# A change to a kernel

A Trainium2 kernel in Tile for eight cores. Each change is traced through the code before it is run; then its result is given, and at the end why.

## The inputs

From the reference program:

~~~python
kernel_name = 'mk_adaln_d2_jaxref_r8_a4f2d6'
~~~

The reference program's inputs, by name, type and shape, before any split over the cores:

~~~text
L0_attn_q: bfloat16 [8, 512, 128]
L0_attn_wq: bfloat16 [128, 128]
L0_attn_wk: bfloat16 [128, 128]
L0_attn_wv: bfloat16 [128, 128]
L0_attn_wo: bfloat16 [128, 128]
L0_ffn_uzman_embeddings: bfloat16 [8, 128]
L0_ffn_W1: bfloat16 [8, 128, 512]
L0_ffn_b1: bfloat16 [8, 512]
L0_ffn_W2: bfloat16 [8, 512, 128]
L0_ffn_b2: bfloat16 [8, 128]
L0_ffn_onbellek_durumu: bfloat16 [8]
L0_c: bfloat16 [8, 128]
L0_wmod: bfloat16 [128, 768]
L1_attn_W_qkv: bfloat16 [384, 128]
L1_ffn_W1: bfloat16 [8, 128, 512]
L1_ffn_b1: bfloat16 [8, 512]
L1_ffn_W2: bfloat16 [8, 512, 128]
L1_ffn_b2: bfloat16 [8, 128]
L1_ffn_Wr: bfloat16 [128, 8]
L1_ffn_br: bfloat16 [8]
L1_c: bfloat16 [8, 128]
L1_wmod: bfloat16 [128, 768]
~~~

## The kernel

This version passes the check below.

~~~python
import concourse.bass as bass
import concourse.tile as tile
from concourse import mybir
from concourse.masks import make_identity
F32 = mybir.dt.float32
BF = mybir.dt.bfloat16
FR = mybir.dt.float32r
AF = mybir.ActivationFunctionType
OP = mybir.AluOpType
AX = mybir.AxisListType
ALL = ("core_a", "core_b", "hbm")
BIG = 1.0e30
def input_shard_spec():
    return {
        "L0_attn_q": (ALL, None, None),
        "L0_c": (ALL, None),
        "L1_c": (ALL, None),
    }
def kernel(tc, ins, outs):
    nc = tc.nc
    V, S, G, T = nc.vector, nc.scalar, nc.gpsimd, nc.tensor
    with (
        tc.sbuf_pool(name="const", bufs=1) as cp,
        tc.sbuf_pool(name="work", bufs=2) as wp,
        tc.sbuf_pool(name="att", bufs=4) as ap,
        tc.sbuf_pool(name="hid", bufs=6) as hp,
        tc.psum_pool(name="pbig", bufs=4) as pbig,
        tc.psum_pool(name="pmid", bufs=2) as pmid,
        tc.psum_pool(name="psml", bufs=2) as psml,
    ):
        def big(shape, dt=F32):
            return pbig.tile(shape, dt, tag="b", name="pb_")
        def mid(shape, dt=F32):
            return pmid.tile(shape, dt, tag="b", name="pm_")
        def sml(shape, dt=F32):
            return psml.tile(shape, dt, tag="b", name="ps_")
        every = cp.tile([128, 2, 8, 256], BF, name="every")
        mine = cp.tile([128, 2, 256], BF, name="mine")
        with tc.manual_schedule():
            cT = [cp.tile([128, 1], BF, name=f"cT{l}") for l in range(2)]
            x0 = cp.tile([128, 4, 128], BF, name="x0")
            wmod = [cp.tile([128, 768], BF, name=f"wmod{l}") for l in range(2)]
            wA = [cp.tile([128, 128], BF, name=f"wA{i}") for i in range(4)]
            W1 = [cp.tile([128, 8, 512], BF, name=f"W1_{l}") for l in range(2)]
            W2 = [cp.tile([128, 8, 4, 128], BF, name=f"W2_{l}") for l in range(2)]
            b1sb = [cp.tile([8, 512], BF, name=f"b1sb{l}") for l in range(2)]
            b2sb = [cp.tile([8, 128], BF, name=f"b2sb{l}") for l in range(2)]
            emb = cp.tile([8, 128], BF, name="emb")
            onb = cp.tile([128, 8], BF, name="onb")
            brb = cp.tile([128, 8], BF, name="brb")
            wr = cp.tile([128, 8], BF, name="wr")
            wB = cp.tile([128, 3, 128], BF, name="wB")
            def ld(out, in_):
                nc.sync.dma_start(out=out, in_=in_)
            def load_w(l, hh):
                es = slice(4 * hh, 4 * hh + 4)
                ld(W2[l][:, es], ins[f"L{l}_ffn_W2"][es].rearrange("e (p c) d -> p e c d", c=4))
                ld(W1[l][:, es, :], ins[f"L{l}_ffn_W1"][es].rearrange("e d h -> d e h"))
            ld(cT[0][:], ins["L0_c"][:, :].rearrange("a k -> k a"))
            ld(x0[:], ins["L0_attn_q"][0].rearrange("(p j) d -> p j d", j=4))
            ld(wmod[0][:], ins["L0_wmod"][:, :])
            for i, n in enumerate(["wq", "wk", "wv", "wo"]):
                ld(wA[i][:], ins["L0_attn_" + n][:, :])
            ld(emb[:], ins["L0_ffn_uzman_embeddings"][:, :])
            ld(b1sb[0][:], ins["L0_ffn_b1"][:, :])
            ld(b2sb[0][:], ins["L0_ffn_b2"][:, :])
            ld(onb[:], ins["L0_ffn_onbellek_durumu"][:].unsqueeze(0).to_broadcast([128, 8]))
            load_w(0, 0)
            load_w(0, 1)
            ld(cT[1][:], ins["L1_c"][:, :].rearrange("a k -> k a"))
            ld(wmod[1][:], ins["L1_wmod"][:, :])
            ld(wB[:], ins["L1_attn_W_qkv"].rearrange("(i e) d -> e i d", i=3))
            ld(b1sb[1][:], ins["L1_ffn_b1"][:, :])
            ld(b2sb[1][:], ins["L1_ffn_b2"][:, :])
            ld(brb[:], ins["L1_ffn_br"][:].unsqueeze(0).to_broadcast([128, 8]))
            ld(wr[:], ins["L1_ffn_Wr"][:, :])
            load_w(1, 0)
            load_w(1, 1)
            onesb = cp.tile([128, 128], BF, name="onesb")
            V.memset(onesb[:], 1.0)
            fillsrc = cp.tile([128, 512], BF, name="fillsrc")
            V.memset(fillsrc[:], 0.0)
            eps = cp.tile([128, 1], F32, name="eps")
            V.memset(eps[:], 1e-5)
            dum = cp.tile([128, 1], F32, name="dum")
            S.preload_act_table_set("natural_log_exp_and_others")
            onesr = cp.tile([128, 128], FR, name="onesr")
            V.tensor_copy(onesr[:], onesb[:])
            mone = cp.tile([128, 1], F32, name="mone")
            V.memset(mone[:], -1.0)
            mhalf = cp.tile([128, 4], F32, name="mhalf")
            V.memset(mhalf[:], -0.5)
            half = cp.tile([128, 4], F32, name="half")
            V.memset(half[:], 0.5)
            idf = cp.tile([128, 128], F32, name="idf")
            make_identity(nc, idf[:])
            idb = cp.tile([128, 128], BF, name="idb")
            V.tensor_copy(idb[:], idf[:])
            mod = [None, None]
            def mod_exp(l):
                e1 = cp.tile([128, 1], F32, name=f"e1m{l}")
                S.activation(e1[:], cT[l][:], AF.Exp, scale=-1.0)
                return e1
            def mod_sl_pool(l, e1):
                sf = cp.tile([128, 1], F32, name=f"sf{l}")
                sl = cp.tile([128, 2], BF, name=f"sl{l}")
                G.tensor_scalar(e1[:], e1[:], 1.0, None, OP.add)
                G.tensor_tensor(e1[:], e1[:], mone[:], OP.pow)
                G.tensor_tensor(sf[:], cT[l][:], e1[:], OP.mult)
                G.tensor_copy(sl[:, 0:1], sf[:])
                G.tensor_tensor(sl[:, 1:2], sf[:], sl[:, 0:1], OP.subtract)
                return sl
            def mod_mm(l, sl):
                pm = sml([128, 6, 2])
                for i in range(6):
                    T.matmul(pm[:, i, :], wmod[l][:, i * 128:(i + 1) * 128], sl[:], start=True, stop=True)
                m = cp.tile([128, 6], F32, name=f"mod{l}")
                V.tensor_reduce(m[:], pm[:], AX.X, OP.add)
                V.tensor_scalar(m[:, 1:6:3], m[:, 1:6:3], 1.0, None, OP.add)
                mod[l] = [m, None]
            def mod_g(l):
                m = mod[l][0]
                s2 = cp.tile([128, 2], F32, name=f"s2_{l}")
                gab = cp.tile([128, 2], F32, name=f"gab_{l}")
                g = m[:, 2:6:3]
                V.tensor_scalar(s2[:], g, 0.0, -0.5, OP.is_ge, OP.add)
                V.scalar_tensor_tensor(gab[:], g, -1.0, g, OP.mult, OP.max)
                V.tensor_scalar(gab[:], gab[:], 2.0, 0.5, OP.mult, OP.max)
                V.tensor_tensor(gab[:], gab[:], s2[:], OP.mult)
                mod[l][1] = gab
            def stats(x, mv, j):
                st = ap.tile([128, 6], F32, name="st")
                V.bn_stats(st[:], x[:, j, :])
                V.bn_aggr(mv[:, j, :], st[:])
            def rstd_act(mv, rs, js):
                lnv = wp.tile([128, 4], F32, name="lnv")
                S.activation(lnv[:, js], mv[:, js, 1], AF.Ln, bias=eps[:])
                S.activation(rs[:, js], lnv[:, js], AF.Exp, scale=-0.5)
            def rstd_pool(mv, rs, js):
                G.tensor_scalar(rs[:, js], mv[:, js, 1], 1e-5, None, OP.add)
                G.tensor_tensor(rs[:, js], rs[:, js], mhalf[:, js], OP.pow)
            def xnorm_v(xn, x, mv, rs, j):
                V.tensor_scalar(xn[:, j, :], x[:, j, :], mv[:, j, 0:1], rs[:, j:j + 1], OP.subtract, OP.mult)
            def xnorm_s(xn, x, rs, nmr, j):
                S.activation(xn[:, j, :], x[:, j, :], AF.Identity, bias=nmr[:, j:j + 1], scale=rs[:, j:j + 1])
            def nmr_(mv, rs, nmr, js):
                V.scalar_tensor_tensor(nmr[:, js], mv[:, js, 0], -1.0, rs[:, js], OP.mult, OP.mult)
            def lnset(nm):
                return (wp.tile([128, 4, 2], F32, name=nm + "mv"), wp.tile([128, 4], F32, name=nm + "rs"),
                        wp.tile([128, 4], F32, name=nm + "nmr"))
            def prep_b1(l):
                pb = sml([128, 4, 8], BF)
                for c in range(4):
                    T.transpose(pb[:, c, :], b1sb[l][:].rearrange("e (p c) -> e c p", c=4)[:, c, :], idb[0:8, 0:8])
                t = cp.tile([128, 4, 8], F32, name=f"b1T{l}")
                V.tensor_copy(t[:], pb[:])
                return t
            b2g, W2g = [None, None], [None, None]
            def prep_gb(l, eng, pg=None):
                if pg is None:
                    dg = cp.tile([128, 128], FR, name=f"dg{l}")
                    V.tensor_scalar(dg[:], idf[:], mod[l][1][:, 1:2], None, OP.mult)
                    pg = sml([128, 128])
                    T.matmul(pg[:], onesr[:], dg[:], start=True, stop=True)
                gbb = cp.tile([128, 128], BF, name=f"gbb{l}")
                (S.copy if eng == "s" else V.tensor_copy)(gbb[:], pg[:])
                b2g[l] = cp.tile([8, 128], F32 if l else FR, name=f"b2g{l}")
                W2g[l] = cp.tile([128, 8, 4, 128], BF, name=f"W2g{l}")
                G.tensor_tensor(b2g[l][:], b2sb[l][:], gbb[0:8, :], OP.mult)
                return gbb
            def w2scale(l, gbb, es):
                for e in es:
                    G.tensor_tensor(W2g[l][:, e], W2[l][:, e], gbb[:].unsqueeze(1).to_broadcast([128, 4, 128]), OP.mult)
            def prep_router0():
                embf = cp.tile([8, 2, 128], F32, name="embf")
                G.tensor_copy(embf[:, 0, :], emb[:])
                esq = cp.tile([8, 128], F32, name="esq")
                en = cp.tile([8, 1], F32, name="en")
                G.tensor_tensor(esq[:], embf[:, 0, :], embf[:, 0, :], OP.mult)
                V.tensor_reduce(en[:], esq[:], AX.X, OP.add)
                G.tensor_tensor(en[:], en[:], half[0:8, 0:1], OP.pow)
                G.tensor_scalar(en[:], en[:], 1e-8, None, OP.add)
                G.tensor_tensor(en[:], en[:], mone[0:8, :], OP.pow)
                G.tensor_scalar(embf[:, 1, :], embf[:, 0, :], en[:], None, OP.mult)
                onb01 = cp.tile([128, 8], F32, name="onb01")
                G.tensor_scalar(onb01[:], onb[:], 0.1, None, OP.mult)
                return embf, onb01
            def prep_router0b(embf):
                pe = sml([128, 2, 8])
                for k in range(2):
                    T.transpose(pe[:, k, :], embf[:, k, :], idf[0:8, 0:8])
                rw0 = cp.tile([128, 16], F32, name="rw0")
                V.tensor_copy(rw0[:], pe[:].rearrange("p a b -> p (a b)"))
                return rw0
            mv, rs, nmr = lnset("a0")
            def fill(t, n):
                for _ in range(n):
                    T.matmul(t, onesb[:], fillsrc[:, 0:t.free_size()], start=True, stop=True)
            warm = sml([128, 512])
            fill(warm[:], 9)
            e1 = mod_exp(0)
            sf0 = cp.tile([128, 1], F32, name="sf0")
            sl = cp.tile([128, 2], BF, name="sl0")
            st = [ap.tile([128, 6], F32, name="st") for _ in range(4)]
            V.bn_stats(st[0][:], x0[:, 0, :])
            V.tensor_scalar(e1[:], e1[:], 1.0, None, OP.add)
            V.bn_stats(st[1][:], x0[:, 1, :])
            V.reciprocal(e1[:], e1[:])
            V.bn_stats(st[2][:], x0[:, 2, :])
            V.tensor_tensor(sf0[:], cT[0][:], e1[:], OP.mult)
            V.bn_stats(st[3][:], x0[:, 3, :])
            V.tensor_copy(sl[:, 0:1], sf0[:])
            V.bn_aggr(mv[:, 0, :], st[0][:])
            V.tensor_tensor(sl[:, 1:2], sf0[:], sl[:, 0:1], OP.subtract)
            for j in range(1, 4):
                V.bn_aggr(mv[:, j, :], st[j][:])
            rstd_act(mv, rs, slice(0, 4))
            pa = sml([128, 128])
            T.matmul(pa[:], wA[0][:], wA[1][:], start=True, stop=True)
            mod_mm(0, sl)
            m0 = mod[0][0]
            warm = mid([128, 512])
            fill(warm[:], 4)
            nmr_(mv, rs, nmr, slice(0, 4))
            xn = wp.tile([128, 4, 128], F32, name="xnf")
            for j in (0, 1):
                xnorm_v(xn, x0, mv, rs, j)
            xnorm_s(xn, x0, rs, nmr, 2)
            xnorm_s(xn, x0, rs, nmr, 3)
            mod_g(0)
            gab0 = mod[0][1]
            A0 = cp.tile([128, 128], FR, name="A0")
            S.activation(A0[:], pa[:], AF.Copy, scale=8.0 ** -0.5)
            wog = cp.tile([128, 128], F32, name="wog")
            dg0 = cp.tile([128, 128], FR, name="dg0")
            hT = wp.tile([128, 512], FR, name="hT0")
            pts = []
            for h in range(2):
                pt = mid([128, 2, 128])
                for jj in range(2):
                    T.transpose(pt[:, jj, :], xn[:, 2 * h + jj, :], idf[:])
                src = pt[:].rearrange("d j p -> d (j p)")
                dst = hT[:, 256 * h:256 * h + 256]
                if h == 0:
                    V.tensor_scalar(dst, src, m0[:, 1:2], m0[:, 0:1], OP.mult, OP.add)
                else:
                    S.activation(dst, src, AF.Identity, bias=m0[:, 0:1], scale=m0[:, 1:2])
            S.activation(wog[:], wA[3][:], AF.Copy, scale=gab0[:, 0:1])
            pv = sml([128, 128], BF)
            T.transpose(pv[:], wA[2][:], idb[:])
            wvT0 = cp.tile([128, 128], FR, name="wvT0")
            V.tensor_copy(wvT0[:], pv[:])
            GT = wp.tile([128, 512], FR, name="GT0")
            hTq = hT[:].rearrange("d (j p) -> d p j", j=4)
            pgs = []
            for q in range(2):
                pg = mid([128, 256])
                T.matmul(pg[:], A0[:], hTq[:, 64 * q:64 * q + 64, :], start=True, stop=True)
                pgs.append(pg)
            S.copy(GT[:, 0:256], pgs[0][:])
            V.tensor_copy(GT[:, 256:512], pgs[1][:])
            V.tensor_scalar(dg0[:], idf[:], gab0[:, 1:2], None, OP.mult)
            pS = []
            def score0(i):
                t = big([128, 512])
                T.matmul(t[:], GT[:, 128 * i:128 * i + 128], hT[:], start=True, stop=True)
                pS.append(t)
            pw = sml([128, 128])
            T.transpose(pw[:], wog[:], idf[:])
            woT = cp.tile([128, 128], F32, name="woT")
            S.copy(woT[:], pw[:])
            pv = mid([128, 4, 128])
            fill(pv[:].rearrange("p a b -> p (a b)"), 2)
            for k in range(2):
                T.matmul(pv[:, k, :], hT[:, k * 128:(k + 1) * 128], wvT0[:], start=True, stop=True)
            score0(0)
            score0(1)
            pgb = sml([128, 128])
            T.matmul(pgb[:], onesr[:], dg0[:], start=True, stop=True)
            gbb0 = prep_gb(0, "s", pgb)
            for k in range(2, 4):
                T.matmul(pv[:, k, :], hT[:, k * 128:(k + 1) * 128], wvT0[:], start=True, stop=True)
            score0(2)
            V0 = wp.tile([128, 4, 128], FR, name="V0")
            P = [None] * 4
            wj = [None] * 4
            Z = [None] * 4
            def soft0(i):
                nm = ap.tile([128, 1], F32, name="nm")
                V.tensor_reduce(nm[:], pS[i][:], AX.X, OP.max, negate=True)
                P[i] = ap.tile([128, 512], FR, name="P0")
                sm = ap.tile([128, 1], F32, name="sm")
                S.activation(P[i][:], pS[i][:], AF.Exp, bias=nm[:], accum_out=sm[:])
                return sm
            def wscale(i, sm):
                rc = ap.tile([128, 1], F32, name="rc")
                V.reciprocal(rc[:], sm[:])
                wj[i] = ap.tile([128, 128], FR, name="wj")
                V.tensor_scalar(wj[i][:], woT[:], rc[:], None, OP.mult)
            def zmat(i, eng):
                pz = mid([128, 4, 128])
                fill(pz[:].rearrange("p a b -> p (a b)"), eng)
                for k in range(4):
                    T.matmul(pz[:, k, :], P[i][:, k * 128:(k + 1) * 128], wj[i][:], start=True, stop=True)
                return pz
            Zt = [wp.tile([128, 4, 2, 128], FR, name="Z") for _ in range(2)]
            def zev(i, pz, eng):
                dst = Zt[i // 2][:, :, i % 2, :]
                if eng == "s":
                    S.copy(dst, pz[:])
                else:
                    V.tensor_copy(dst, pz[:])
            x1 = wp.tile([128, 4, 128], F32, name="x1")
            mvb, rsb, nmrb = lnset("b0")
            def ymat(h):
                py = sml([128, 2, 128])
                for k in range(4):
                    T.matmul(py[:], V0[:, k, :], Zt[h][:, k], start=(k == 0), stop=(k == 3))
                return py
            def x1make(h, py):
                st = [ap.tile([128, 6], F32, name="st") for _ in range(2)]
                for jj in range(2):
                    V.tensor_tensor(x1[:, 2 * h + jj, :], py[:, jj, :], x0[:, 2 * h + jj, :], OP.add)
                for jj in range(2):
                    V.bn_stats(st[jj][:], x1[:, 2 * h + jj, :])
                for jj in range(2):
                    V.bn_aggr(mvb[:, 2 * h + jj, :], st[jj][:])
            s0 = soft0(0)
            S.copy(V0[:], pv[:])
            s1 = soft0(1)
            w2scale(0, gbb0, range(0, 3))
            wscale(0, s0)
            score0(3)
            z0 = zmat(0, 2)
            s2 = soft0(2)
            zev(0, z0, "s")
            wscale(1, s1)
            z1 = zmat(1, 2)
            s3 = soft0(3)
            zev(1, z1, "s")
            wscale(2, s2)
            z2 = zmat(2, 2)
            b1T = [prep_b1(0)]
            wscale(3, s3)
            y0 = ymat(0)
            zev(2, z2, "s")
            z3 = zmat(3, 0)
            x1make(0, y0)
            zev(3, z3, "s")
            lo, hi = slice(0, 2), slice(2, 4)
            rstd_act(mvb, rsb, lo)
            wf = mid([128, 512])
            fill(wf[:], 3)
            y1 = ymat(1)
            e1_1 = mod_exp(1)
            S.preload_act_table_set("gelu_and_others")
            embf, onb01 = prep_router0()
            wf = mid([128, 512])
            fill(wf[:], 1)
            xnb = wp.tile([128, 4, 128], F32, name="xnf")
            xnorm_v(xnb, x1, mvb, rsb, 0)
            xnorm_v(xnb, x1, mvb, rsb, 1)
            x1make(1, y1)
            rstd_pool(mvb, rsb, hi)
            sl1 = mod_sl_pool(1, e1_1)
            w2scale(0, gbb0, range(3, 5))
            def moe_T(l, xn, h, hT, hF, engs):
                m = mod[l][0]
                pt = sml([128, 2, 128])
                for jj in range(2):
                    T.transpose(pt[:, jj, :], xn[:, 2 * h + jj, :], idf[:])
                src = pt[:].rearrange("d j p -> d (j p)")
                c = slice(256 * h, 256 * h + 256)
                V.tensor_scalar(hT[:, c], src, m[:, 4:5], m[:, 3:4], OP.mult, OP.add)
                if l == 0:
                    V.tensor_scalar(hF[:, c], src, m[:, 4:5], m[:, 3:4], OP.mult, OP.add)
                else:
                    S.activation(hF[:, c], src, AF.Identity, bias=m[:, 3:4], scale=m[:, 4:5])
            def up(l, e, hid, hT, h, plan):
                if h is None:
                    for c in range(4):
                        ph = big([128, 512])
                        T.matmul(ph[:], W1[l][:, e].rearrange("d (p c) -> d c p", c=4)[:, c, :], hT[:], start=True, stop=True)
                        act(l, e, c, hid[:, c, :], ph[:], plan[c])
                else:
                    tk = slice(256 * h, 256 * h + 256)
                    for cc in range(2):
                        ph = big([128, 2, 256])
                        for c in range(2):
                            T.matmul(ph[:, c, :], W1[l][:, e].rearrange("d (p c) -> d c p", c=4)[:, 2 * cc + c, :], hT[:, tk], start=True, stop=True)
                        for c in range(2):
                            act(l, e, 2 * cc + c, hid[:, 2 * cc + c, tk], ph[:, c, :], plan[2 * cc + c])
            def act(l, e, c, dst, src, eng):
                b = b1T[l][:, c, e:e + 1]
                if eng == "s":
                    S.activation(dst, src, AF.Gelu if l == 0 else AF.Relu, bias=b)
                else:
                    V.tensor_scalar(dst, src, b, 0.0, OP.add, OP.max)
            def down(l, e, hid, js):
                po = mid([128, len(js), 128])
                for n, j in enumerate(js):
                    for c in range(4):
                        T.matmul(po[:, n, :], hid[:, c, j * 128:(j + 1) * 128], W2g[l][:, e, c, :], start=(c == 0), stop=(c == 3))
                return po
            L1 = {}
            def prep_L1_a(sl1):
                mod_mm(1, sl1)
                mod_g(1)
            def prep_L1_b1():
                L1["dg"] = cp.tile([128, 128], FR, name="dg1")
                V.tensor_scalar(L1["dg"][:], idf[:], mod[1][1][:, 1:2], None, OP.mult)
                L1["wvg"] = cp.tile([128, 128], BF, name="wvg")
                V.tensor_scalar(L1["wvg"][:], wB[:, 2, :], mod[1][1][:, 0:1], None, OP.mult)
            def prep_L1_b2():
                pg = sml([128, 128])
                T.matmul(pg[:], onesr[:], L1["dg"][:], start=True, stop=True)
                pa = sml([128, 128])
                T.matmul(pa[:], wB[:, 0, :], wB[:, 1, :], start=True, stop=True)
                gbb1 = prep_gb(1, "v", pg)
                L1["A"] = cp.tile([128, 128], BF, name="A1")
                V.tensor_scalar(L1["A"][:], pa[:], 128.0 ** -0.5, None, OP.mult)
                return gbb1
            def prep_L1_b3():
                pv = sml([128, 128], BF)
                T.transpose(pv[:], L1["wvg"][:], idb[:])
                L1["wvT"] = cp.tile([128, 128], BF, name="wvT1")
                V.tensor_copy(L1["wvT"][:], pv[:])
                b1T.append(prep_b1(1))
                rb = cp.tile([128, 4, 8], BF, name="rb")
                V.tensor_scalar(rb[:], b1T[1][:], 0.0, None, OP.max)
                L1["rb"] = rb
            def prep_L1_c():
                L1["rw"] = cp.tile([128, 8], F32, name="rw1")
                G.tensor_copy(L1["rw"][:], wr[:])
                L1["br"] = cp.tile([128, 8], F32, name="brf")
                G.tensor_copy(L1["br"][:], brb[:])
                L1["Va"] = wp.tile([128, 4, 136], BF, name="V1")
                G.memset(L1["Va"][:, :, 128:130], 1.0)
            def prep_cd1():
                pc = sml([128, 8])
                for e in range(8):
                    for c in range(4):
                        T.matmul(pc[:, e:e + 1], W2g[1][:, e, c, :], L1["rb"][:, c, e:e + 1], start=(c == 0), stop=(c == 3))
                cT_ = cp.tile([128, 8], F32, name="cT_")
                S.copy(cT_[:], pc[:])
                pc2 = sml([8, 128])
                T.transpose(pc2[:], cT_[:], idf[:])
                L1["pc2"] = pc2
                L1["cE"] = cp.tile([8, 128], F32, name="cE")
            def prep_cd2():
                S.copy(L1["cE"][:], L1["pc2"][:])
                cS = cp.tile([8, 128], F32, name="cS")
                G.tensor_tensor(cS[:], L1["cE"][:], b2g[1][:], OP.add)
                L1["cS"] = cS
            def prep_cd3():
                onesf8 = cp.tile([8, 8], F32, name="onesf8")
                G.memset(onesf8[:], 1.0)
                pc3 = sml([8, 128])
                T.matmul(pc3[:], onesf8[:], L1["cS"][:], start=True, stop=True)
                L1["Cd"] = cp.tile([8, 128], FR, name="Cd")
                V.tensor_tensor(L1["Cd"][:], pc3[:], L1["cE"][:], OP.subtract)
            hTm = wp.tile([128, 512], BF, name="hTm")
            hF = wp.tile([128, 512], F32, name="hF")
            moe_T(0, xnb, 0, hTm, hF, None)
            hids = {}
            for e in range(3):
                hids[e] = hp.tile([128, 4, 512], BF, name="hid")
            up(0, 0, hids[0], hTm, 0, "ssss")
            for j in (2, 3):
                xnorm_v(xnb, x1, mvb, rsb, j)
            up(0, 1, hids[1], hTm, 0, "ssss")
            moe_T(0, xnb, 1, hTm, hF, None)
            rw0 = prep_router0b(embf)
            up(0, 0, hids[0], hTm, 1, "ssss")
            b8 = [128, 4, 8]
            sq = wp.tile([128, 512], BF, name="sq")
            V.tensor_tensor(sq[:], hF[:], hF[:], OP.mult)
            pr = sml([128, 4, 32])
            for j in range(4):
                T.matmul(pr[:, j, 0:16], hF[:, j * 128:(j + 1) * 128], rw0[:], start=True, stop=True)
            pn = sml([128, 4])
            for j in range(4):
                T.matmul(pn[:, j:j + 1], sq[:, j * 128:(j + 1) * 128], onesb[:, 0:1], start=True, stop=True)
            up(0, 1, hids[1], hTm, 1, "ssss")
            nq = wp.tile([128, 4], F32, name="nq")
            V.tensor_copy(nq[:], pn[:])
            G.tensor_tensor(nq[:], nq[:], half[:], OP.pow)
            r = wp.tile([128, 4, 16], F32, name="r")
            V.tensor_copy(r[:], pr[:, :, 0:16])
            prep_L1_a(sl1)
            w2scale(0, gbb0, range(5, 8))
            mn = wp.tile([128, 4], F32, name="mn")
            V.tensor_reduce(mn[:], r[:, :, 0:8], AX.X, OP.min)
            sc = wp.tile(b8, F32, name="sc")
            tmp = wp.tile(b8, F32, name="tmp")
            V.tensor_scalar(nq[:], nq[:], 1e-8, None, OP.add)
            V.tensor_tensor(tmp[:], r[:, :, 0:8], mn[:].unsqueeze(2).to_broadcast(b8), OP.is_equal)
            V.reciprocal(nq[:], nq[:])
            prep_L1_b1()
            V.tensor_tensor(sc[:], r[:, :, 8:16], nq[:].unsqueeze(2).to_broadcast(b8), OP.mult)
            V.tensor_tensor(sc[:], sc[:], onb01[:].unsqueeze(1).to_broadcast(b8), OP.add)
            V.scalar_tensor_tensor(sc[:], tmp[:], -BIG, sc[:], OP.mult, OP.add)
            m1 = wp.tile([128, 4], F32, name="m1")
            V.tensor_reduce(m1[:], sc[:], AX.X, OP.max)
            e1 = wp.tile(b8, F32, name="e1")
            V.tensor_tensor(e1[:], sc[:], m1[:].unsqueeze(2).to_broadcast(b8), OP.is_equal)
            V.scalar_tensor_tensor(sc[:], e1[:], -BIG, sc[:], OP.mult, OP.add)
            m2 = wp.tile([128, 4], F32, name="m2")
            V.tensor_reduce(m2[:], sc[:], AX.X, OP.max)
            e2 = wp.tile(b8, F32, name="e2")
            V.tensor_tensor(m1[:], m1[:], m2[:], OP.subtract)
            V.tensor_tensor(e2[:], sc[:], m2[:].unsqueeze(2).to_broadcast(b8), OP.is_equal)
            w1 = wp.tile([128, 4], F32, name="w1")
            up(0, 2, hids[2], hTm, None, "ssss")
            S.activation(w1[:], m1[:], AF.Tanh, scale=0.5)
            po0 = down(0, 0, hids[0], [0, 1, 2, 3])
            po1 = down(0, 1, hids[1], [0, 1, 2, 3])
            gbb1 = prep_L1_b2()
            hids[3] = hp.tile([128, 4, 512], BF, name="hid")
            up(0, 3, hids[3], hTm, None, "ssss")
            w2 = wp.tile([128, 4], F32, name="w2")
            V.tensor_scalar(w2[:], w1[:], -0.5, 0.5, OP.mult, OP.add)
            V.tensor_scalar(w1[:], w1[:], 0.5, 0.5, OP.mult, OP.add)
            V.tensor_tensor(e2[:], e2[:], w2[:].unsqueeze(2).to_broadcast(b8), OP.mult)
            V.tensor_tensor(e1[:], e1[:], w1[:].unsqueeze(2).to_broadcast(b8), OP.mult)
            w = wp.tile(b8, F32, name="w")
            V.tensor_tensor(w[:], e1[:], e2[:], OP.add)
            prep_L1_c()
            w2scale(1, gbb1, range(8))
            def acc_t(w, js):
                pw_ = sml([8, len(js), 128])
                for n, j in enumerate(js):
                    T.transpose(pw_[:, n, :], w[:, j, :], idf[:])
                wT = wp.tile([8, 4, 128], FR, name="wT")
                V.tensor_copy(wT[:, 0:len(js), :], pw_[:])
                return wT
            def acc_m(wT, cst, js):
                pb = sml([128, len(js), 128])
                for n, j in enumerate(js):
                    T.matmul(pb[:, n, :], wT[:, n, :], cst[:], start=True, stop=True)
                return pb
            def acc_init(w, cst, x, js, acc):
                pb = acc_m(acc_t(w, js), cst, js)
                V.tensor_tensor(acc[:, js[0]:js[-1] + 1, :], pb[:], x[:, js[0]:js[-1] + 1, :], OP.add)
            def combine(po, w, e, js, acc, out=None):
                for n, j in enumerate(js):
                    V.scalar_tensor_tensor((out or acc)[:, j, :], po[:, n, :], w[:, j, e:e + 1], acc[:, j, :], OP.mult, OP.add)
            acc = wp.tile([128, 4, 128], F32, name="acc0")
            x2 = acc
            J4 = [0, 1, 2, 3]
            mvc, rsc, nmrc = lnset("a1")
            for j in J4:
                V.scalar_tensor_tensor(acc[:, j, :], po0[:, j, :], w[:, j, 0:1], x1[:, j, :], OP.mult, OP.add)
            combine(po1, w, 1, J4, acc)
            for e in range(4, 8):
                hids[e] = hp.tile([128, 4, 512], BF, name="hid")
            def dc(e):
                combine(down(0, e, hids[e], J4), w, e, J4, acc)
            up(0, 4, hids[4], hTm, None, "ssss")
            dc(2)
            wT = acc_t(w, J4)
            dc(3)
            up(0, 5, hids[5], hTm, None, "ssss")
            prep_L1_b3()
            dc(4)
            up(0, 6, hids[6], hTm, None, "ssss")
            pb = acc_m(wT, b2g[0], J4)
            V.tensor_tensor(acc[:], pb[:], acc[:], OP.add)
            dc(5)
            up(0, 7, hids[7], hTm, None, "ssss")
            S.preload_act_table_set("natural_log_exp_and_others")
            po = down(0, 6, hids[6], J4)
            combine(po, w, 6, J4, acc)
            po = down(0, 7, hids[7], J4)
            wf = big([128, 512])
            fill(wf[:], 9)
            st = [ap.tile([128, 6], F32, name="st") for _ in range(4)]
            for h in range(2):
                for j in (2 * h, 2 * h + 1):
                    V.scalar_tensor_tensor(acc[:, j, :], po[:, j, :], w[:, j, 7:8], acc[:, j, :], OP.mult, OP.add)
                for j in (2 * h, 2 * h + 1):
                    V.bn_stats(st[j][:], acc[:, j, :])
                for j in (2 * h, 2 * h + 1):
                    V.bn_aggr(mvc[:, j, :], st[j][:])
                rstd_act(mvc, rsc, (lo, hi)[h])
            m1c = mod[1][0]
            xn = wp.tile([128, 4, 128], BF, name="xn1")
            for j in range(2):
                xnorm_v(xn, x2, mvc, rsc, j)
            hT = wp.tile([128, 512], BF, name="hT1")
            pts = []
            for h in range(2):
                if h == 1:
                    xnorm_v(xn, x2, mvc, rsc, 2)
                    xnorm_v(xn, x2, mvc, rsc, 3)
                pt = mid([128, 2, 128], BF)
                for jj in range(2):
                    T.transpose(pt[:, jj, :], xn[:, 2 * h + jj, :], idb[:])
                src = pt[:].rearrange("d j p -> d (j p)")
                dst = hT[:, 256 * h:256 * h + 256]
                if h == 0:
                    S.activation(dst, src, AF.Identity, bias=m1c[:, 0:1], scale=m1c[:, 1:2])
                    wf = big([128, 512])
                    fill(wf[:], 2)
                else:
                    V.tensor_scalar(dst, src, m1c[:, 1:2], m1c[:, 0:1], OP.mult, OP.add)
            GT = wp.tile([128, 512], BF, name="GT1")
            for q in range(2):
                pg = mid([128, 256])
                T.matmul(pg[:], L1["A"][:], hT[:, 256 * q:256 * q + 256], start=True, stop=True)
                (S.copy if q == 0 else V.tensor_copy)(GT[:, 256 * q:256 * q + 256], pg[:])
            Va = L1["Va"]
            pv = mid([128, 4, 128])
            for k in range(4):
                T.matmul(pv[:, k, :], hT[:, k * 128:(k + 1) * 128], L1["wvT"][:], start=True, stop=True)
            S.copy(Va[:, :, 0:128], pv[:])
            x3 = wp.tile([128, 4, 128], F32, name="x3")
            mvd, rsd, nmrd = lnset("b1")
            def scores(h):
                dg = wp.tile([128, 2, 128], BF, name="dgm")
                nm = wp.tile([128, 2], F32, name="nm2")
                for ii in range(2):
                    i = 2 * h + ii
                    t = big([128, 512])
                    T.matmul(t[:], GT[:, 128 * i:128 * i + 128], hT[:], start=True, stop=True)
                    V.tensor_reduce(nm[:, ii:ii + 1], t[:], AX.X, OP.max, negate=True)
                for ii in range(2):
                    V.tensor_scalar(dg[:, ii, :], idb[:], nm[:, ii:ii + 1], None, OP.mult)
                return dg
            def st_mm(h):
                ts = []
                for kk in range(2):
                    t = big([128, 2, 256])
                    for k in range(2):
                        T.matmul(t[:, k, :], hT[:, (2 * kk + k) * 128:(2 * kk + k + 1) * 128], GT[:, 256 * h:256 * h + 256], start=(k == 0), stop=False)
                    ts.append(t)
                return ts
            def dg_exp(h, dg, ts):
                PT = wp.tile([128, 4, 256], BF, name="PT")
                for kk in range(2):
                    T.matmul(ts[kk][:], onesb[:], dg[:].rearrange("p i q -> p (i q)").unsqueeze(1).to_broadcast([128, 2, 256]), start=False, stop=True)
                    S.activation(PT[:, 2 * kk:2 * kk + 2, :], ts[kk][:], AF.Exp)
                return PT
            def pvm(h, PT):
                po = mid([128, 2, 130])
                for ii in range(2):
                    for k in range(4):
                        T.matmul(po[:, ii, :], PT[:, k, 128 * ii:128 * ii + 128], Va[:, k, 0:130], start=(k == 0), stop=(k == 3))
                return po
            def x3make(h, po):
                rc = ap.tile([128, 2], F32, name="rc2")
                st = [ap.tile([128, 6], F32, name="st") for _ in range(2)]
                V.reciprocal(rc[:], po[:, :, 128])
                for ii in range(2):
                    j = 2 * h + ii
                    V.scalar_tensor_tensor(x3[:, j, :], po[:, ii, 0:128], rc[:, ii:ii + 1], x2[:, j, :], OP.mult, OP.add)
                for ii in range(2):
                    V.bn_stats(st[ii][:], x3[:, 2 * h + ii, :])
                for ii in range(2):
                    V.bn_aggr(mvd[:, 2 * h + ii, :], st[ii][:])
            def moe_T2(xn, h, hT, hF):
                m = mod[1][0]
                pt = [sml([128, 128]) for _ in range(2)]
                for jj in range(2):
                    T.transpose(pt[jj][:], xn[:, 2 * h + jj, :], idf[:])
                for o, (ev, es) in ((hT, (0, 1)), (hF, (1, 0))):
                    c = 256 * h + 128 * ev
                    V.tensor_scalar(o[:, c:c + 128], pt[ev][:], m[:, 4:5], m[:, 3:4], OP.mult, OP.add)
                    c = 256 * h + 128 * es
                    S.activation(o[:, c:c + 128], pt[es][:], AF.Identity, bias=m[:, 3:4], scale=m[:, 4:5])
            xn = wp.tile([128, 4, 128], F32, name="xnf")
            hTm = wp.tile([128, 512], BF, name="hTm")
            hF = wp.tile([128, 512], F32, name="hF")
            acc = wp.tile([128, 4, 128], F32, name="acc1")
            wl = wp.tile(b8, F32, name="wl")
            def ln_half(h):
                js = slice(2 * h, 2 * h + 2)
                rstd_act(mvd, rsd, js)
                nmr_(mvd, rsd, nmrd, js)
                xnorm_v(xn, x3, mvd, rsd, 2 * h)
                xnorm_s(xn, x3, rsd, nmrd, 2 * h + 1)
            def route_half(h):
                js = slice(2 * h, 2 * h + 2)
                b4 = [128, 2, 8]
                pr = sml([128, 2, 32])
                for n in range(2):
                    j = 2 * h + n
                    T.matmul(pr[:, n, 0:8], hF[:, j * 128:(j + 1) * 128], L1["rw"][:], start=True, stop=True)
                lg = wp.tile(b4, F32, name="lg")
                V.tensor_tensor(lg[:], pr[:, :, 0:8], L1["br"][:].unsqueeze(1).to_broadcast(b4), OP.add)
                mx = wp.tile([128, 2], F32, name="mx")
                V.tensor_reduce(mx[:], lg[:], AX.X, OP.max)
                V.tensor_tensor(wl[:, js, :], lg[:], mx[:].unsqueeze(2).to_broadcast(b4), OP.is_equal)
            dga = scores(0)
            ta = st_mm(0)
            dgb = scores(1)
            prep_cd1()
            PTa = dg_exp(0, dga, ta)
            tb = st_mm(1)
            PTb = dg_exp(1, dgb, tb)
            prep_cd2()
            poa = pvm(0, PTa)
            x3make(0, poa)
            ln_half(0)
            prep_cd3()
            pob = pvm(1, PTb)
            wf = big([128, 512])
            fill(wf[:], 4)
            moe_T2(xn, 0, hTm, hF)
            x3make(1, pob)
            mv_ = mine[:].rearrange("p h (j d) -> p (h j) d", j=2)
            order = [(h, e) for h in range(2) for e in range(8)]
            hid1 = {}
            def finish_e(n):
                h, e = order[n]
                js = [2 * h, 2 * h + 1]
                po = down(1, e, hid1[n], js)
                for m_, j in enumerate(js):
                    V.scalar_tensor_tensor((mv_ if e == 7 else acc)[:, j, :], po[:, m_, :], wl[:, j, e:e + 1],
                                           (x3 if e == 0 else acc)[:, j, :], OP.mult, OP.add)
            for n, (h, e) in enumerate(order):
                hid1[n] = hp.tile([128, 4, 512], BF, name="hid")
                up(1, e, hid1[n], hTm, h, "sssv")
                if n == 0:
                    route_half(0)
                    ln_half(1)
                if n == 1:
                    moe_T2(xn, 1, hTm, hF)
                if n == 3:
                    route_half(1)
                if n >= 1:
                    finish_e(n - 1)
                if e == 3:
                    js = [2 * h, 2 * h + 1]
                    wT1 = acc_t(wl, js)
                if e == 5:
                    pb1 = acc_m(wT1, L1["Cd"], js)
                    V.tensor_tensor(acc[:, js[0]:js[1] + 1, :], pb1[:], acc[:, js[0]:js[1] + 1, :], OP.add)
            finish_e(15)
        with tc.collective(replica_groups=[list(range(8))], shared_outs=[every[:]], sems=2) as cc:
            incs = []
            for h in range(2):
                incs.append(cc.remote_dma_broadcast_einops(every[:, h], mine[:, h], remote_sem=cc.sems[h], repeat="R p f -> S p R f"))
            for h in range(2):
                cc.wait_inc(cc.sems[h], incs[h], acquire=[every[:, h]])
        for h in range(2):
            nc.sync.dma_start(out=outs[0].rearrange("r (p h j) d -> h p r (j d)", j=2, h=2)[h], in_=every[:, h])
~~~

## The check

Each version is built for the chip and then run in the instruction-level simulator with its race detector on. The run must end, and the outputs must be finite and agree with the reference within bounds. A version can fail by a data race, a semaphore race, a deadlock, NaN or inf, wrong values, a read of memory that it has not written, or a refusal by the build. The simulator fills memory that was never written with NaN and refuses most reads of bytes that still belong to an earlier tile. Tile gives a tile its slot at its first write; tiles of one tag take their slots in the order in which the code first writes them, while other ready work may be reordered; a deadlock over slots is found when the kernel is built.

## Change 1, to the kernel above

~~~diff
--- before.py
+++ after.py
@@ -371,7 +371,10 @@
                     T.transpose(pt[:, jj, :], xn[:, 2 * h + jj, :], idf[:])
                 src = pt[:].rearrange("d j p -> d (j p)")
                 c = slice(256 * h, 256 * h + 256)
-                V.tensor_scalar(hT[:, c], src, m[:, 4:5], m[:, 3:4], OP.mult, OP.add)
+                if h == 0:
+                    S.activation(hT[:, c], src, AF.Identity, bias=m[:, 3:4], scale=m[:, 4:5])
+                else:
+                    V.tensor_scalar(hT[:, c], src, m[:, 4:5], m[:, 3:4], OP.mult, OP.add)
                 if l == 0:
                     V.tensor_scalar(hF[:, c], src, m[:, 4:5], m[:, 3:4], OP.mult, OP.add)
                 else:
@@ -463,6 +466,13 @@
             hF = wp.tile([128, 512], F32, name="hF")
             moe_T(0, xnb, 0, hTm, hF, None)
             hids = {}
+            def up_c(e, c):
+                ph = big([128, 512])
+                T.matmul(ph[:], W1[0][:, e].rearrange("d (p c) -> d c p", c=4)[:, c, :], hTm[:], start=True, stop=True)
+                act(0, e, c, hids[e][:, c, :], ph[:], "s")
+            def down_j(po, e, j):
+                for c in range(4):
+                    T.matmul(po[:, j, :], hids[e][:, c, j * 128:(j + 1) * 128], W2g[0][:, e, c, :], start=(c == 0), stop=(c == 3))
             for e in range(3):
                 hids[e] = hp.tile([128, 4, 512], BF, name="hid")
             up(0, 0, hids[0], hTm, 0, "ssss")
@@ -513,11 +523,13 @@
             w1 = wp.tile([128, 4], F32, name="w1")
             up(0, 2, hids[2], hTm, None, "ssss")
             S.activation(w1[:], m1[:], AF.Tanh, scale=0.5)
-            po0 = down(0, 0, hids[0], [0, 1, 2, 3])
-            po1 = down(0, 1, hids[1], [0, 1, 2, 3])
             gbb1 = prep_L1_b2()
             hids[3] = hp.tile([128, 4, 512], BF, name="hid")
-            up(0, 3, hids[3], hTm, None, "ssss")
+            po0, po1 = mid([128, 4, 128]), mid([128, 4, 128])
+            for c in range(4):
+                up_c(3, c)
+                for j in (0, 1) if c % 2 == 0 else (2, 3):
+                    down_j((po0, po1)[c // 2], c // 2, j)
             w2 = wp.tile([128, 4], F32, name="w2")
             V.tensor_scalar(w2[:], w1[:], -0.5, 0.5, OP.mult, OP.add)
             V.tensor_scalar(w1[:], w1[:], 0.5, 0.5, OP.mult, OP.add)
@@ -556,37 +568,47 @@
                 hids[e] = hp.tile([128, 4, 512], BF, name="hid")
             def dc(e):
                 combine(down(0, e, hids[e], J4), w, e, J4, acc)
-            up(0, 4, hids[4], hTm, None, "ssss")
-            dc(2)
-            wT = acc_t(w, J4)
-            dc(3)
-            up(0, 5, hids[5], hTm, None, "ssss")
-            prep_L1_b3()
-            dc(4)
-            up(0, 6, hids[6], hTm, None, "ssss")
-            pb = acc_m(wT, b2g[0], J4)
-            V.tensor_tensor(acc[:], pb[:], acc[:], OP.add)
-            dc(5)
-            up(0, 7, hids[7], hTm, None, "ssss")
+            for e in range(4, 8):
+                po = mid([128, 4, 128])
+                for c in range(4):
+                    up_c(e, c)
+                    down_j(po, e - 2, c)
+                combine(po, w, e - 2, J4, acc)
+                if e == 4:
+                    wT = acc_t(w, J4)
+                if e == 5:
+                    prep_L1_b3()
+                if e == 6:
+                    pb = acc_m(wT, b2g[0], J4)
+                    V.tensor_tensor(acc[:], pb[:], acc[:], OP.add)
             S.preload_act_table_set("natural_log_exp_and_others")
             po = down(0, 6, hids[6], J4)
             combine(po, w, 6, J4, acc)
-            po = down(0, 7, hids[7], J4)
+            p7 = [mid([128, 2, 128]), sml([128, 2, 128])]
+            for h in range(2):
+                for n in range(2):
+                    j = 2 * h + n
+                    for c in range(4):
+                        T.matmul(p7[h][:, n, :], hids[7][:, c, j * 128:(j + 1) * 128], W2g[0][:, 7, c, :], start=(c == 0), stop=(c == 3))
             wf = big([128, 512])
             fill(wf[:], 9)
             st = [ap.tile([128, 6], F32, name="st") for _ in range(4)]
+            xn = wp.tile([128, 4, 128], BF, name="xn1")
             for h in range(2):
-                for j in (2 * h, 2 * h + 1):
-                    V.scalar_tensor_tensor(acc[:, j, :], po[:, j, :], w[:, j, 7:8], acc[:, j, :], OP.mult, OP.add)
+                for n in range(2):
+                    j = 2 * h + n
+                    V.scalar_tensor_tensor(acc[:, j, :], p7[h][:, n, :], w[:, j, 7:8], acc[:, j, :], OP.mult, OP.add)
                 for j in (2 * h, 2 * h + 1):
                     V.bn_stats(st[j][:], acc[:, j, :])
                 for j in (2 * h, 2 * h + 1):
                     V.bn_aggr(mvc[:, j, :], st[j][:])
                 rstd_act(mvc, rsc, (lo, hi)[h])
+                if h == 0:
+                    G.tensor_tensor(nmrc[:, lo], mvc[:, lo, 0], rsc[:, lo], OP.mult)
+                    G.tensor_scalar(nmrc[:, lo], nmrc[:, lo], -1.0, None, OP.mult)
             m1c = mod[1][0]
-            xn = wp.tile([128, 4, 128], BF, name="xn1")
-            for j in range(2):
-                xnorm_v(xn, x2, mvc, rsc, j)
+            xnorm_v(xn, x2, mvc, rsc, 0)
+            xnorm_s(xn, x2, rsc, nmrc, 1)
             hT = wp.tile([128, 512], BF, name="hT1")
             pts = []
             for h in range(2):
@@ -625,7 +647,10 @@
                     T.matmul(t[:], GT[:, 128 * i:128 * i + 128], hT[:], start=True, stop=True)
                     V.tensor_reduce(nm[:, ii:ii + 1], t[:], AX.X, OP.max, negate=True)
                 for ii in range(2):
-                    V.tensor_scalar(dg[:, ii, :], idb[:], nm[:, ii:ii + 1], None, OP.mult)
+                    if h == 0:
+                        S.activation(dg[:, ii, :], idb[:], AF.Copy, scale=nm[:, ii:ii + 1])
+                    else:
+                        V.tensor_scalar(dg[:, ii, :], idb[:], nm[:, ii:ii + 1], None, OP.mult)
                 return dg
             def st_mm(h):
                 ts = []
@@ -694,18 +719,16 @@
             dga = scores(0)
             ta = st_mm(0)
             dgb = scores(1)
-            prep_cd1()
             PTa = dg_exp(0, dga, ta)
             tb = st_mm(1)
+            poa = pvm(0, PTa)
             PTb = dg_exp(1, dgb, tb)
-            prep_cd2()
-            poa = pvm(0, PTa)
             x3make(0, poa)
             ln_half(0)
-            prep_cd3()
             pob = pvm(1, PTb)
+            prep_cd1()
             wf = big([128, 512])
-            fill(wf[:], 4)
+            fill(wf[:], 3)
             moe_T2(xn, 0, hTm, hF)
             x3make(1, pob)
             mv_ = mine[:].rearrange("p h (j d) -> p (h j) d", j=2)
@@ -718,6 +741,7 @@
                 for m_, j in enumerate(js):
                     V.scalar_tensor_tensor((mv_ if e == 7 else acc)[:, j, :], po[:, m_, :], wl[:, j, e:e + 1],
                                            (x3 if e == 0 else acc)[:, j, :], OP.mult, OP.add)
+            wT1, pb1 = None, None
             for n, (h, e) in enumerate(order):
                 hid1[n] = hp.tile([128, 4, 512], BF, name="hid")
                 up(1, e, hid1[n], hTm, h, "sssv")
@@ -726,16 +750,19 @@
                     ln_half(1)
                 if n == 1:
                     moe_T2(xn, 1, hTm, hF)
-                if n == 3:
+                    prep_cd2()
+                    prep_cd3()
+                if n == 4:
                     route_half(1)
-                if n >= 1:
-                    finish_e(n - 1)
+                if n >= 2:
+                    finish_e(n - 2)
                 if e == 3:
                     js = [2 * h, 2 * h + 1]
                     wT1 = acc_t(wl, js)
                 if e == 5:
                     pb1 = acc_m(wT1, L1["Cd"], js)
                     V.tensor_tensor(acc[:, js[0]:js[1] + 1, :], pb1[:], acc[:, js[0]:js[1] + 1, :], OP.add)
+            finish_e(14)
             finish_e(15)
         with tc.collective(replica_groups=[list(range(8))], shared_outs=[every[:]], sems=2) as cc:
             incs = []
~~~

### Trace

1. Hunks in diff order.
- `moe_T`: the `hT` half for `h == 0` goes to ScalarE.
- New `up_c` and `down_j`: one `big` tile per chunk, and matmuls into a given `po`.
- L0 experts 0, 1 and 3: `po0, po1` (`pmid`) are filled between chunks of expert 3.
- L0 experts 4 to 7: up and down are interleaved per chunk, and `wT`, `prep_L1_b3` and `pb` move into the loop.
- Expert 7 down: `p7` takes one `pmid` and one `psml` tile. `xn1` is created earlier, `nmrc[:, lo]` is written on GpSimd, and token block 1 is normalised on ScalarE.
- `scores(0)`: `dg` is built on ScalarE.
- L1 attention: `pvm(0)` goes ahead of `dg_exp(1)`, `prep_cd1` goes after `pvm(1)`, and the fill drops to 3.
- L1 loop: `prep_cd2`/`prep_cd3` at n=1, `route_half(1)` at n=4, `finish_e(n - 2)`, and an extra `finish_e(14)`.

2. `moe_T`, h=0. `pt` is fp32 PSUM, read by ScalarE with `[128,1]` pointers `m[:, 3:4]` and `m[:, 4:5]` from SBUF, and `hTm` is bf16 in SBUF. The function computes func(scale·in + bias), so the value equals `src*m4 + m3`. ScalarE and VectorE both read `pt`'s bank. Could they collide? Tile serializes two engines on one bank of one tensor, so they are ordered.

3. Experts 0, 1 and 3. c=0: `up_c(3,0)`, then `down_j(po0, 0, 0)` and j=1. c=1: po0 j=2,3. c=2 and c=3: po1, expert 1, j=0..3. All eight 128-column groups are written, each closed before the next starts in its bank, so a `first_mm` clear of bits harms no open group. `hids[0]` and `hids[1]` were fully written by the two half calls of `up`. `W2g[0]` experts 0 and 1 were scaled by `w2scale(0, gbb0, range(0, 3))`. `po0` and `po1` fill both `pmid` slots; the next `pmid` tile is `po` at e=4, written after `combine(po1, ...)` in the code, so its slot frees first.

4. Experts 4 to 7. e=4: chunk c of expert 4, then `down_j(po, 2, c)` as token block c. e=5 reads hids[3], e=6 hids[4], e=7 hids[5]; experts 6 and 7 follow separately, so all eight are summed once. `hid` has 6 slots: hids[6] needs hids[0] released, whose last readers are in the expert 3 loop; hids[7] needs hids[1], likewise. `psml` here: `pw_` is copied inside `acc_t`, `pv` and the b1 transpose are copied inside `prep_L1_b3`, and `pb` is added at once. None stays unread across a later pair.

5. Expert 7. `p7[0]` serves blocks 0,1 and `p7[1]` blocks 2,3, each [128,2,128] fp32 = 1 KiB, within a bank. The reads use `p7[h][:, n, :]` with matching j. `nmrc[:, lo]` = mean·rstd, then times −1, on SBUF operands only, so GpSimd is legal. `xnorm_s(..., 1)` reads `nmr[:, 1:2]`, inside lo. Its value, x·rstd − mean·rstd, matches the form it replaces. Blocks 2 and 3 still use `xnorm_v`.

6. `scores(0)` with `AF.Copy, scale=nm` gives idb·nm, the same diagonal. `pvm(0, PTa)` reads PTa, written by `dg_exp(0)` earlier, and `Va`, written before `scores`. `poa` is read by `x3make(0)` before any third `pmid` tile. These moves close.

7. `prep_cd1` and `prep_cd2` are now far apart. `pc2 = sml([8, 128])` is written by a TensorE transpose and stored in `L1["pc2"]`; its only reader is `S.copy(L1["cE"][:], L1["pc2"][:])` in `prep_cd2`. Formerly only `big` and `mid` tiles were created between them. Now, after `prep_cd1`, come `moe_T2(xn, 0, ...)`, n=0 with `route_half(0)`, and n=1 with `moe_T2(xn, 1, ...)`, and only then `prep_cd2()`. Does `psml` (bufs=2, tag "b") have room?

8. Slots by hand. `pc` takes slot A; `pc2` takes slot B. `S.copy(cT_[:], pc[:])` frees A. In `moe_T2(xn, 0)`, `pt = [sml([128, 128]) for _ in range(2)]` needs two slots: the transpose into pt[0] takes A, the transpose into pt[1] needs another. B is held by `pc2` until `prep_cd2`.

9. Could A come free again for pt[1]? pt[0] has two readers: the VectorE write of `hT` and the ScalarE write of `hF`. In the `hT` pass (`ev, es = 0, 1`) ScalarE reads pt[1]; in the `hF` pass (`1, 0`) ScalarE reads pt[0]. The pt[0] read thus sits behind the pt[1] read on ScalarE, a strict FIFO. The pt[1] read waits for the transpose, the transpose waits for a slot, and A waits for that later ScalarE read.

10. Could B come free? The `pc2` copy is also on ScalarE, later in the code than the `moe_T2(xn, 0)` activations, `up(1, 0)`, `ln_half(1)`, `up(1, 1)` and `moe_T2(xn, 1)`. It too is behind the pt[1] read. Both ways of freeing a slot close a cycle. Reordering the ready ScalarE copy ahead would break it, but this code lies inside `with tc.manual_schedule():`, whose name says that the written order is kept; its implementation is not printed.

11. Remaining L1 loop. `finish_e(0)` at n=2 writes acc blocks 0,1 from x3 before the add at n=5; `finish_e(8)` at n=10 precedes the add at n=13; `finish_e(7)` at n=9 writes `mine`. The last trip runs `finish_e(13)`, then 14 and 15 follow. `route_half(1)` at n=4 precedes the wl read at n=10 and `acc_t` at n=11. `hid1` needs three live tiles of six. `Cd` is written at n=1 and read at n=5. The arithmetic is right.

12. Weighing: values, operands and the other pools hold. The one fault is `pc2` holding a `psml` slot across a `moe_T2` that needs both. In written order it is certain, and since slot deadlocks are found when the kernel is built, it should appear there, before any simulation. The doubt is whether ScalarE work may be hoisted. The forecast is a deadlock.

Verdict before the run: it deadlocks (chance of passing: 8 in 100).

### Result

The version deadlocked.

~~~text
concourse.bass_interp.DeadlockException: Deadlock detected!
Tile ps__1077 (needed by I-1079, InstMatmult from kernel.py::690) is waiting for a slot of tag 'b' of pool 'psml' (bufs=2); all of that tag's slots are held by ps__1069, ps__1076.
If the tiles on a line above must be live at the same time, raise bufs= for their tag or give some of them another tag.
Core 0, ins I-1081, InstActivation from kernel.py::695 deadlocked waiting for instruction I-1079, InstMatmult from kernel.py::690 to complete in instruction I-1081
Core 0, ins I-1082, InstTensorScalarPtr from kernel.py::693 deadlocked waiting for instruction I-1081, InstActivation from kernel.py::695 to complete in instruction I-1082
Core 0, ins I-1083, InstActivation from kernel.py::695 deadlocked waiting for instruction I-1081, InstActivation from kernel.py::695 to start in instruction I-1083
Core 0, ins I-1087, InstReciprocal from kernel.py::678 deadlocked waiting for instruction I-1082, InstTensorScalarPtr from kernel.py::693 to start in instruction I-1087
Core 0, ins I-1088, InstTensorScalarPtr from kernel.py::681 deadlocked waiting for instruction I-1087, InstReciprocal from kernel.py::678 to complete in instruction I-1088
Core 0, ins I-1089, InstTensorScalarPtr from kernel.py::681 deadlocked waiting for instruction I-1087, InstReciprocal from kernel.py::678 to complete in instruction I-1089
Core 0, ins I-1089, InstTensorScalarPtr from kernel.py::681 deadlocked waiting for instruction I-1088, InstTensorScalarPtr from kernel.py::681 to start in instruction I-1089
Core 0, ins I-1090, InstBNStats from kernel.py::683 deadlocked waiting for instruction I-1088, InstTensorScalarPtr from kernel.py::681 to complete in instruction I-1090
Core 0, ins I-1090, InstBNStats from kernel.py::683 deadlocked waiting for instruction I-1089, InstTensorScalarPtr from kernel.py::681 to start in instruction I-1090
Core 0, ins I-1091, InstBNStats from kernels/tile_o
~~~

## Trying a fix

Steps 7 to 10 found this fault: `ps__1077` is `pt[1]`, `ps__1076` is `pt[0]`, and `ps__1069` is then `pc2`. I-1083 sits behind I-1081, which waits for I-1079. The message is cut. The repair must read `pc2` before `moe_T2(xn, 0, ...)`; moving `prep_cd2()` alone does that.

~~~diff
--- before.py
+++ after.py
@@ -728,4 +728,5 @@
             pob = pvm(1, PTb)
             prep_cd1()
+            prep_cd2()
             wf = big([128, 512])
             fill(wf[:], 3)
@@ -751,5 +752,4 @@
                 if n == 1:
                     moe_T2(xn, 1, hTm, hF)
-                    prep_cd2()
                     prep_cd3()
                 if n == 4:
~~~

The ScalarE copy of `pc2` now precedes both transposes of `moe_T2(xn, 0, ...)`, so both `psml` slots come free. `pc3` comes after `moe_T2(xn, 1, ...)`, whose readers all precede it. `cE` and `cS` are single constant tiles, so holding them until n=1 adds no space. Counted in written order, every other `psml`, `pmid`, `pbig` and `hid` tile finds a slot. The remaining risk is a second fault hidden behind the build-time deadlock. Chance of passing: 91 in 100.

The patched version passed the check.

The run confirms that copying `pc2` ahead of `moe_T2(xn, 0, ...)` cures the deadlock and shows no second fault; the patched version was not run on a chip. "The repair must read `pc2` before" is too strong: moving the transpose into `pc2` to `prep_cd2` at n=1 is another place, proven by no printed run. The patch gives up the late place of `prep_cd2`, so ScalarE waits for that transpose before the `moe_T2(xn, 0, ...)` activations.

## Why change 1 failed

The rule comes from the message: a tile waits while all slots of its tag are held. When, under a kept instruction order, the read that would free a slot stands behind work that needs that same slot, and no other slot of the tag can come free, the wait never ends.

In the earlier passing kernel `prep_cd2` came right after `dg_exp(1, ...)`, before any `moe_T2`. Between the two halves the only PSUM tiles created were the `big` ones of `st_mm(1)`.

On a chip. The build stops while the instructions are being ordered, so no program exists and nothing reaches a chip.

The trace in hindsight. Steps 7 to 10 decided it and name the real cycle. Step 7 is false in "Formerly only `big` and `mid` tiles were created between them": the only PSUM tiles there were the two `big` tiles of `st_mm(1)`, with no `mid` tile. The conclusion is unaffected. Step 10 rested on the name of `manual_schedule`, whose code is not printed; the result settles that doubt for this case, since the ScalarE copy was not hoisted. The trace named no second fault, and the patched version showed none.

To carry over. When a change moves the first write or the last read of a tile under a kept instruction order, list every tile of the same pool tag first written between them. If the held tile and these need more than `bufs` slots at once, and a read that must end before the held slot is freed waits, on its own engine or through another, for work that the missing slot blocks, the order is a deadlock.
